# A change to a kernel

A Trainium2 kernel in raw Bass. Each change is traced through the code before it is run; then its result is given, and at the end why.

## The inputs

The reference program's inputs, by name, type and shape:

~~~text
r_dense_x: float32 [512, 128]
ids: int32 [512, 26]
tbl_0: float32 [1250, 128]
tbl_1: float32 [12500, 128]
tbl_2: float32 [1250, 128]
tbl_3: float32 [1000, 128]
tbl_4: float32 [1250, 128]
tbl_5: float32 [1250, 128]
tbl_6: float32 [125000, 128]
tbl_7: float32 [12500, 128]
tbl_8: float32 [1250, 128]
tbl_9: float32 [1000, 128]
tbl_10: float32 [1000, 128]
tbl_11: float32 [1250, 128]
tbl_12: float32 [1000, 128]
tbl_13: float32 [12500, 128]
tbl_14: float32 [12500, 128]
tbl_15: float32 [12500, 128]
tbl_16: float32 [12500, 128]
tbl_17: float32 [1250, 128]
tbl_18: float32 [12500, 128]
tbl_19: float32 [12500, 128]
tbl_20: float32 [1250, 128]
tbl_21: float32 [1250, 128]
tbl_22: float32 [1000, 128]
tbl_23: float32 [1250, 128]
tbl_24: float32 [1250, 128]
tbl_25: float32 [1000, 128]
W_top1: float32 [479, 512]
b_top1: float32 [512]
W_top2: float32 [512, 256]
b_top2: float32 [256]
W_top3: float32 [256, 1]
~~~

## The kernel

This version passes the check below. Lines that stand in the diff are not repeated here, as marked.

~~~python
from contextlib import ExitStack
import concourse.bass as bass
from concourse import mybir
F32 = mybir.dt.float32
F32R = mybir.dt.float32r
I32 = mybir.dt.int32
ALU = mybir.AluOpType
ACT = mybir.ActivationFunctionType
P = 128
TILES = 4
BATCH = TILES * P
FIELDS = 26
SLOTS = FIELDS + 1
D = 128
VOCAB = [1250, 12500, 1250, 1000, 1250, 1250, 125000, 12500, 1250, 1000, 1000, 1250, 1000,
         12500, 12500, 12500, 12500, 1250, 12500, 12500, 1250, 1250, 1000, 1250, 1250, 1000]
LOOK_FIELDS = [3, 9, 10, 12, 22, 25, 0, 2, 4, 5]
GATHER_FIELDS = [f for f in range(FIELDS) if f not in LOOK_FIELDS]
NL = len(LOOK_FIELDS)
NG = len(GATHER_FIELDS)
DENSE = NL
SLOT_FIELDS = LOOK_FIELDS + [FIELDS] + GATHER_FIELDS
CHUNKS = [-(-VOCAB[f] // P) for f in LOOK_FIELDS]
MAX_CHUNKS = max(CHUNKS)
CHUNK_KINDS = sorted(set(CHUNKS))
# ... lines 26 to 46 stand in the diff
H2 = 256
N1 = H1 // P
N2 = H2 // P
HALF = N1 // 2
JQ = P // 4
QB = JQ // 2
PACKS = [
    (16, 0, [(1, 0, 11), (0, 1, 16)]),
    (8, 0, [(1, 0, 8), (0, 1, 8)]),
    (4, 0, [(8, 8, 3), (1, 0, 4), (0, 1, 4)]),
    (24, 16, [(1, 0, 3), (0, 1, 8)]),
    (2, 0, [(4, 4, 6), (1, 0, 2), (0, 1, 2)]),
    (1, 0, [(2, 2, 13)]),
    (26, 24, [(0, 1, 2)]),
]
PACK_ENDS = [0, 2, 6]
DOTS = [(16, 11, 1), (4, 12, 3), (1, 3, len(PACKS))]
def pack_order():
    order = []
    for g0, f0, dims in PACKS:
        box = [(f0, g0)]
        for step_g, step_f, count in dims:
            box = [(f + n * step_f, g + n * step_g) for f, g in box for n in range(count)]
        order += box
    return order
PAIRS = SLOTS * (SLOTS - 1) // 2
assert sorted(pack_order()) == [(f, g) for f in range(SLOTS) for g in range(f + 1, SLOTS)]
PAIR_CHUNKS = -(-PAIRS // P)
def pack_count(dims):
    n = 1
    for _, _, count in dims:
        n *= count
    return n
for _c, _end in enumerate(PACK_ENDS):
    assert sum(pack_count(dims) for _, _, dims in PACKS[:_end + 1]) >= min(PAIRS, (_c + 1) * P)
def turn_index(t, g):
    return 1 + t * NGROUPS + g
def build(nc, ids_gather, ids_look, x, tables, looks, w1, b1, w2, b2, w3, out):
    with ExitStack() as ctx:
        def sb(name, shape, dt=F32):
            return ctx.enter_context(nc.sbuf_tensor(name, shape, dt))
        def sem(name):
            return ctx.enter_context(nc.semaphore(name))
        ident = sb("ident", [P, P])
        zeros = sb("zeros", [P, P])
        row_ids = sb("row_ids", [P, len(CHUNK_KINDS), MAX_CHUNKS])
        minus_ids = sb("minus_ids", [P, len(CHUNK_KINDS), MAX_CHUNKS])
        ids_rows = sb("ids_rows", [P, TILES * NG], I32)
        ids_wide = sb("ids_wide", [P, WIDE_HELD, 2 * BATCH], I32)
        with nc.sbuf_tensor("table", [P, ARENA, D], F32) as table:
            pass
        low = sb("low", [P, ARENA, D], F32R)
# ... lines 99 to 108 stand in the diff
        w1_sb = sb("w1_sb", [P, PAIR_CHUNKS + 1, H1])
        w2_sb = sb("w2_sb", [P, N1, H2])
        w3_sb = sb("w3_sb", [P, N2])
        b1_sb = sb("b1_sb", [P, N1])
        b2_sb = sb("b2_sb", [P, N2])
        h1 = sb("h1", [P, N1, P])
        h2 = sb("h2", [P, N2, P])
        y = sb("y", [1, BATCH])
        turn_ps = ctx.enter_context(nc.psum_tensor("turn_ps", [P, 2, 512], F32))
        gram_ps = ctx.enter_context(nc.psum_tensor("gram_ps", [P, 2, 512], F32))
# ... lines 119 to 138 stand in the diff
        gram_done = sem("gram_done")
        dots_ready = sem("dots_ready")
        pairs_packed = sem("pairs_packed")
        pairs_turned = sem("pairs_turned")
        pairs_saved = [sem("pairs_saved_act"), sem("pairs_saved_dve")]
        h1_done = sem("h1_done")
        h1_saved = [sem("h1_saved_dve"), sem("h1_saved_act")]
        h2_done = sem("h2_done")
        h2_saved = [sem("h2_saved_dve"), sem("h2_saved_act")]
        y_done = sem("y_done")
        y_saved = sem("y_saved")
        out_landed = sem("out_landed")
        def part(arena, i):
            return arena[:, PLACE[i]:PLACE[i] + CHUNKS[i], :]
        def kind(j):
            return CHUNK_KINDS.index(STEPS[j])
        def h1_cols(n):
            return look_ps[:, 2 + n // HALF, (n % HALF) * P:(n % HALF + 1) * P]
# ... lines 157 to 170 stand in the diff
            def table_dma(i):
                if FREED_BY[i] is not None:
                    sp.wait_ge(step_used, STEP0[FREED_BY[i] + 1])
# ... lines 174 to 181 stand in the diff
            table_dma(3)
# ... lines 183 to 201 stand in the diff
        def _(pool):
            for n, chunks in enumerate(CHUNK_KINDS):
                nc.gpsimd.iota(row_ids[:, n, 0:chunks], pattern=[[1, chunks]], base=0, channel_multiplier=chunks,
                               allow_small_or_imprecise_dtypes=True).then_inc(consts_ready, 1)
            nc.gpsimd.memset(ident[:], 0.0).then_inc(blank, 1)
            pool.wait_ge(blank, 1)
            nc.gpsimd.affine_select(out=ident[:], in_=ident[:], compare_op=ALU.not_equal, fill=1.0, base=0,
# ... lines 209 to 406 stand in the diff
                dve.wait_ge(gram_done, t + 1)
                done = at = 0
                for piece, (first, count, until) in enumerate(DOTS):
                    products = gram_ps[:, :, 0:QB * SLOTS].rearrange("p h (q g) -> p g h q", g=SLOTS)
                    nc.vector.transpose(dots[:, first:first + count, :], products[:, first:first + count]
                                        ).then_inc(dots_ready, 1)
                    dve.wait_ge(dots_ready, t * len(DOTS) + piece + 1)
                    for m in range(done, until):
                        g, f, dims = PACKS[m]
                        n = pack_count(dims)
                        src = bass.AP(tensor=dots[:].tensor, offset=g * 32 + f,
                                      ap=[[SLOTS * 32, P]] + [[32 * step_g + step_f, count]
                                                              for step_g, step_f, count in dims])
                        names = "abc"[:len(dims)]
                        dst = pairs[:, at:at + n]
                        if len(dims) > 1:
                            dst = dst.rearrange(f"p ({' '.join(names)}) -> p {' '.join(names)}",
                                                **{a: d[2] for a, d in zip(names, dims)})
                        ins = copy(dst, src)
                        if m in PACK_ENDS:
                            ins.then_inc(pairs_packed, 1)
                        at += n
                    done = until
            def save_pairs(t):
                dve.wait_ge(pairs_turned, (t + 1) * PAIR_CHUNKS)
                copy(pairs_t[:, 2, :], turned_pairs(2)).then_inc(pairs_saved[1], 1)
            def save_h1(t):
                dve.wait_ge(h1_done, t * 2 + 1)
                for n in range(HALF):
                    nc.vector.tensor_scalar(h1[:, n, :], h1_cols(n), b1_sb[:, n:n + 1],
                                            0.0, ALU.add, ALU.max).then_inc(h1_saved[0], 1)
            def save_h2(t):
                dve.wait_ge(h2_done, t * 2 + 1)
                nc.vector.tensor_scalar(h2[:, 0, :], look_ps[:, 0, 0:P], b2_sb[:, 0:1], 0.0, ALU.add,
                                        ALU.max).then_inc(h2_saved[0], 1)
            nc.vector.memset(zeros[:], 0.0).then_inc(zeros_ready, 1)
            nc.vector.memset(pairs[:, PAIRS:], 0.0)
            dve.wait_ge(consts_ready, len(CHUNK_KINDS))
# ... lines 445 to 456 stand in the diff
                make_low(2 * j + 1)
# ... lines 458 to 465 stand in the diff
                save_pairs(t)
                save_h1(t)
                save_h2(t)
        @block.scalar
        def _(act):
            copy = nc.scalar.copy
# ... lines 472 to 485 stand in the diff
                                     bias=minus_ids[:, kind(j), k:k + 1]).then_inc(apart_ready, 1)
                act.wait_ge(apart_ready, m + 1)
                nc.scalar.activation(onehot[:, q % RING, :], apart[:], ACT.Relu, bias=1.0, scale=-1.0
# ... lines 489 to 504 stand in the diff
                act.wait_ge(turned, n + 1)
                copy(tile_vecs(t, slice(s, s + GROUP)),
                     turn_ps[:, n % 2, :].rearrange("p (s b o) -> p b s o", s=GROUP, o=2)).then_inc(turn_saved, 1)
            def save_pairs(t):
                for c in range(2):
                    act.wait_ge(pairs_turned, t * PAIR_CHUNKS + c + 1)
                    copy(pairs_t[:, c, :], turned_pairs(c)).then_inc(pairs_saved[0], 1)
            def save_h1(t):
                act.wait_ge(h1_done, t * 2 + 2)
                for n in range(HALF, N1):
                    nc.scalar.activation(h1[:, n, :], h1_cols(n), ACT.Relu,
                                         bias=b1_sb[:, n:n + 1]).then_inc(h1_saved[1], 1)
            def save_h2(t):
                act.wait_ge(h2_done, t * 2 + 2)
                nc.scalar.activation(h2[:, 1, :], look_ps[:, 1, 0:P], ACT.Relu,
                                     bias=b2_sb[:, 1:2]).then_inc(h2_saved[1], 1)
# ... lines 521 to 580 stand in the diff
            save_y(3)
def kernel(**inputs):
    import numpy as np
    import concourse.bacc as bacc
    from concourse.bass_utils import run_bass_kernel_spmd
    row_of = {}
    for i in range(SLOTS):
        for j in range(i + 1, SLOTS):
            row_of[i, j] = len(row_of)
    order = [row_of[tuple(sorted((SLOT_FIELDS[f], SLOT_FIELDS[g])))] for f, g in pack_order()]
    w1_in = np.asarray(inputs["W_top1"])
    w1 = np.zeros(((PAIR_CHUNKS + 1) * P, H1), w1_in.dtype)
    w1[:PAIRS] = w1_in[np.array(order)]
    w1[PAIR_CHUNKS * P:] = w1_in[PAIRS:]
    ids = np.asarray(inputs["ids"])
    arrays = {
        "ids_gather": ids[:, GATHER_FIELDS].reshape(TILES, P, NG).transpose(1, 0, 2).reshape(P, -1),
        "ids_look": ids[:, LOOK_FIELDS].T.reshape(-1),
        "x": inputs["r_dense_x"],
        "w1": w1.reshape(PAIR_CHUNKS + 1, P, H1).transpose(1, 0, 2).reshape(P, -1),
        "b1": np.asarray(inputs["b_top1"]).reshape(N1, P).T,
        "w2": inputs["W_top2"],
        "b2": np.asarray(inputs["b_top2"]).reshape(N2, P).T,
        "w3": np.asarray(inputs["W_top3"]).reshape(N2, P).T,
    }
    for i, f in enumerate(LOOK_FIELDS):
        rows = np.asarray(inputs[f"tbl_{f}"])
        padded = np.zeros((CHUNKS[i] * P, D), rows.dtype)
        padded[:VOCAB[f]] = rows
        arrays[f"tbl_{f}"] = padded
    for f in GATHER_FIELDS:
        arrays[f"tbl_{f}"] = inputs[f"tbl_{f}"]
    nc = bacc.Bacc("TRN2", target_bir_lowering=False, num_devices=1)
    given, dram = {}, {}
    for name, a in arrays.items():
        given[f"{name}_dram"] = np.ascontiguousarray(a)
        dram[name] = nc.dram_tensor(f"{name}_dram", given[f"{name}_dram"].shape,
                                    mybir.dt.from_np(given[f"{name}_dram"].dtype), kind="ExternalInput").ap()
    out = nc.dram_tensor("out_dram", (BATCH, 1), F32, kind="ExternalOutput").ap()
    build(nc, dram["ids_gather"], dram["ids_look"], dram["x"], {f: dram[f"tbl_{f}"] for f in GATHER_FIELDS},
          [dram[f"tbl_{f}"] for f in LOOK_FIELDS], dram["w1"], dram["b1"], dram["w2"], dram["b2"], dram["w3"], out)
    result = run_bass_kernel_spmd(nc, [given], core_ids=[0])
    return result.results[0]["out_dram"]
~~~

## The check

Each version is built for the chip and then run in the instruction-level simulator with its race detector on. The run must end, and the outputs must be finite and agree with the reference within bounds. A version can fail by a data race, a semaphore race, a deadlock, NaN or inf, wrong values, a read of memory that it has not written, or a refusal by the build. The simulator fills memory that was never written with NaN and refuses most reads of bytes that still belong to an earlier tile.

## Change 1, to the kernel above

~~~diff
--- before.py
+++ after.py
@@ -26,21 +26,23 @@
 COUPLES = NL // 2
 STEPS = [CHUNKS[2 * j] for j in range(COUPLES)]
 STEP0 = [sum(STEPS[:j]) for j in range(COUPLES + 1)]
-ACT_STEPS = [1, 1, 1, 2, 2]
+ACT_STEPS = [0, 1, 1, 1, 1]
 DVE_STEPS = [STEPS[j] - ACT_STEPS[j] for j in range(COUPLES)]
 DVE_STEP0 = [sum(DVE_STEPS[:j]) for j in range(COUPLES + 1)]
 ACT_STEP0 = [sum(ACT_STEPS[:j]) for j in range(COUPLES + 1)]
-RING = 6
+RING = 8
 WIDE_HELD = 2
-HEAD_STEPS = 4
-CODE_SHIFT = 9
+HEAD = 4
 assert all(CHUNKS[2 * j] == CHUNKS[2 * j + 1] for j in range(COUPLES))
-ARENA = 48
-PLACE = [0, 8, 16, 24, 32, 40, 0, 10, 20, 30]
-FREED_BY = [None] * 6 + [0, 1, 1, 2]
-for _i in range(6, NL):
-    _last = max(f for f in range(6) if PLACE[f] < PLACE[_i] + CHUNKS[_i] and PLACE[_i] < PLACE[f] + CHUNKS[f])
+assert STEPS[0] <= RING
+ARENA = 68
+PLACE = [0, 8, 16, 24, 32, 40, 48, 58, 0, 10]
+FREED_BY = [None] * 8 + [0, 1]
+for _i in range(8, NL):
+    _last = max(f for f in range(8) if PLACE[f] < PLACE[_i] + CHUNKS[_i] and PLACE[_i] < PLACE[f] + CHUNKS[f])
     assert FREED_BY[_i] == _last // 2
+HELD = 2
+PASSES = TILES // HELD
 GROUP = 4
 NGROUPS = NG // GROUP
 H1 = 512
@@ -99,10 +101,11 @@
         high = sb("high", [P, ARENA, D], F32R)
         onehot = sb("onehot", [P, RING, 2 * BATCH], F32R)
         apart = sb("apart", [P, 2 * BATCH])
-        rows = sb("rows", [P, TILES * NG, D])
+        rows = sb("rows", [P, HELD * NG, D])
         x_rows = sb("x_rows", [P, TILES, D])
         dense = sb("dense", [P, BATCH])
-        vecs = sb("vecs", [P, BATCH // 2, SLOTS, 2])
+        vecs = sb("vecs", [P, HELD * P // 2, SLOTS, 2])
+        known = sb("known", [P, (BATCH - HELD * P) // 2, NL + 1, 2])
         dots = sb("dots", [P, SLOTS, 32])
         pairs = sb("pairs", [P, PAIR_CHUNKS * P])
         pairs_t = sb("pairs_t", [P, PAIR_CHUNKS, P])
@@ -119,20 +122,26 @@
         look_ps = ctx.enter_context(nc.psum_tensor("look_ps", [P, 4, 512], F32))
         ids_landed = sem("ids_landed")
         wide_landed = [sem(f"wide_landed{j}") for j in range(COUPLES)]
+        wide_first_landed = sem("wide_first_landed")
+        table_first_landed = sem("table_first_landed")
         table_landed = [sem(f"table_landed{i}") for i in range(NL)]
         x_landed, w1_landed, w2_landed, small_landed = sem("x_landed"), sem("w1_landed"), sem("w2_landed"), sem("small_landed")
-        rows_landed = [[sem(f"rows_landed{t}_{g}") for g in range(NGROUPS)] for t in range(TILES)]
+        rows_landed = [[sem(f"rows_landed{h}_{g}") for g in range(NGROUPS)] for h in range(HELD)]
         blank = sem("blank")
         consts_ready = sem("consts_ready")
         zeros_ready = sem("zeros_ready")
-        minus_ready = sem("minus_ready")
         high_ready = sem("high_ready")
         low_ready = sem("low_ready")
         hot_dve = sem("hot_dve")
         hot_act = sem("hot_act")
+        hot_first = sem("hot_first")
+        high_first = sem("high_first")
+        low_first = sem("low_first")
         apart_ready = sem("apart_ready")
+        minus_ready = sem("minus_ready")
         step_used = sem("step_used")
         look_saved = sem("look_saved")
+        known_saved = sem("known_saved")
         last_look_saved = sem("last_look_saved")
         turned = sem("turned")
         turn_saved = sem("turn_saved")
@@ -157,14 +166,20 @@
         def turned_pairs(c):
             return look_ps[:, 1 - c % 2, (2 + c // 2) * P:(3 + c // 2) * P]
         def tile_vecs(t, slots):
-            return vecs[:, t * P // 2:(t + 1) * P // 2, slots, :]
+            h = t % HELD
+            return vecs[:, h * P // 2:(h + 1) * P // 2, slots, :]
+        def head_part(arena):
+            return arena[:, PLACE[0]:PLACE[0] + HEAD, :]
+        def rest_part(arena):
+            return arena[:, PLACE[0] + HEAD:PLACE[0] + CHUNKS[0], :]
         block = ctx.enter_context(nc.Block())
         @block.sync
         def _(sp):
             def wide_dma(j):
                 if j >= WIDE_HELD:
                     sp.wait_ge(hot_dve, DVE_STEP0[j - WIDE_HELD + 1])
-                    sp.wait_ge(hot_act, ACT_STEP0[j - WIDE_HELD + 1])
+                    if ACT_STEP0[j - WIDE_HELD + 1] > 0:
+                        sp.wait_ge(hot_act, ACT_STEP0[j - WIDE_HELD + 1])
                 sp.dma_start(ids_wide[:, j % WIDE_HELD, :],
                              ids_look[j * 2 * BATCH:(j + 1) * 2 * BATCH].rearrange("(o n) -> o n", o=1)
                              .to_broadcast([P, 2 * BATCH])).then_inc(wide_landed[j], 16)
@@ -174,8 +189,14 @@
                 sp.dma_start(part(table, i), looks[i].rearrange("(p k) d -> p k d", p=P)
                              ).then_inc(table_landed[i], 16)
             sp.dma_start(ids_rows[:], ids_gather).then_inc(ids_landed, 16)
-            wide_dma(0)
-            table_dma(0)
+            first_table = looks[0].rearrange("(p k) d -> p k d", p=P)
+            first_ids = ids_look[0:2 * BATCH].rearrange("(f n) -> f n", f=2)
+            sp.dma_start(ids_wide[:, 0, 0:BATCH], first_ids[0:1].to_broadcast([P, BATCH])
+                         ).then_inc(wide_first_landed, 16)
+            sp.dma_start(head_part(table), first_table[:, 0:HEAD]).then_inc(table_first_landed, 16)
+            sp.dma_start(rest_part(table), first_table[:, HEAD:]).then_inc(table_landed[0], 16)
+            sp.dma_start(ids_wide[:, 0, BATCH:], first_ids[1:2].to_broadcast([P, BATCH])
+                         ).then_inc(wide_landed[0], 16)
             table_dma(1)
             wide_dma(1)
             table_dma(2)
@@ -183,19 +204,19 @@
             sp.dma_start(x_rows[:], x.rearrange("(t p) d -> p t d", p=P)).then_inc(x_landed, 16)
             table_dma(4)
             table_dma(5)
+            table_dma(6)
             wide_dma(2)
-            table_dma(6)
-            wide_dma(3)
             table_dma(7)
             table_dma(8)
+            wide_dma(3)
+            table_dma(9)
             wide_dma(4)
-            table_dma(9)
             sp.dma_start(w1_sb[:].rearrange("p c n -> p (c n)"), w1).then_inc(w1_landed, 16)
             sp.dma_start(b1_sb[:], b1).then_inc(small_landed, 16)
             sp.dma_start(b2_sb[:], b2).then_inc(small_landed, 16)
             sp.dma_start(w3_sb[:], w3).then_inc(small_landed, 16)
             sp.dma_start(w2_sb[:], w2.rearrange("(n p) m -> p n m", p=P)).then_inc(w2_landed, 16)
-            sp.wait_ge(y_saved, TILES)
+            sp.wait_ge(y_saved, TILES + 1)
             sp.dma_start(out.rearrange("b o -> o b"), y[:]).then_inc(out_landed, 16)
             sp.wait_ge(out_landed, 16)
         @block.gpsimd
@@ -209,198 +230,181 @@
                                     pattern=[[-1, P]], channel_multiplier=1).then_inc(consts_ready, 1)
             pool.wait_ge(ids_landed, 16)
             for t in range(TILES):
+                h = t % HELD
                 for i in range(NG):
+                    if t >= HELD and i % GROUP == 0:
+                        pool.wait_ge(turned, turn_index(t - HELD, i // GROUP) + 1)
                     nc.gpsimd.indirect_dma_start(
-                        rows[:, t * NG + i, :], None, tables[GATHER_FIELDS[i]],
+                        rows[:, h * NG + i, :], None, tables[GATHER_FIELDS[i]],
                         bass.IndirectOffsetOnAxis(ap=ids_rows[:, t * NG + i:t * NG + i + 1], axis=0)
-                    ).then_inc(rows_landed[t][i // GROUP], 16)
+                    ).then_inc(rows_landed[h][i // GROUP], 16)
         @block.tensor
         def _(pe):
+            def first_look_up(f):
+                head = HEAD if f == 0 else 1
+                order = [(name, k) for name in ("high", "low") for k in range(head)]
+                order += [(name, k) for k in range(head, STEPS[0]) for name in ("high", "low")]
+                for name, k in order:
+                    if name == "high":
+                        pe.wait_ge(hot_first if f == 0 else hot_dve, k + 1)
+                    if f == 0 and k == 0:
+                        pe.wait_ge(high_first if name == "high" else low_first, 1)
+                    if k == head or f == 1 and k == 0:
+                        pe.wait_ge(high_ready if name == "high" else low_ready, f + 1)
+                    weights = part(high if name == "high" else low, f)[:, k, :]
+                    mm = nc.tensor.matmul(look_ps[:, f, :], weights, onehot[:, k, f * BATCH:(f + 1) * BATCH],
+                                          start=(name == "high" and k == 0),
+                                          stop=(name == "low" and k == STEPS[0] - 1))
+                    if f == 1 and name == "low":
+                        mm.then_inc(step_used, 1)
             def look_up(j):
                 if j >= 2:
                     pe.wait_ge(look_saved, j - 1)
-                head = HEAD_STEPS if j == 0 else 1
-                order = [(f, name, k) for name in ("high", "low") for f in range(2) for k in range(head)]
-                order += [(f, name, k) for k in range(head, STEPS[j]) for f in range(2) for name in ("high", "low")]
-                for f, name, k in order:
-                    i = 2 * j + f
-                    if f == 0 and name == "high":
-                        if k < DVE_STEPS[j]:
-                            pe.wait_ge(hot_dve, DVE_STEP0[j] + k + 1)
-                        else:
-                            pe.wait_ge(hot_act, ACT_STEP0[j] + k - DVE_STEPS[j] + 1)
-                    if k == 0:
-                        pe.wait_ge(high_ready if name == "high" else low_ready, i + 1)
-                    weights = part(high if name == "high" else low, i)[:, k, :]
-                    mm = nc.tensor.matmul(look_ps[:, j % 2 * 2 + f, :], weights,
-                                          onehot[:, (STEP0[j] + k) % RING, f * BATCH:(f + 1) * BATCH],
-                                          start=(name == "high" and k == 0),
-                                          stop=(name == "low" and k == STEPS[j] - 1))
-                    if f == 1 and name == "low":
-                        mm.then_inc(step_used, 1)
-                    if j == COUPLES - 1 and f == 1 and name == "low" and k % 2 == 1 and k < 2 * NGROUPS:
-                        turn(0, k // 2)
+                for k in range(STEPS[j]):
+                    if k < DVE_STEPS[j]:
+                        pe.wait_ge(hot_dve, DVE_STEP0[j] + k + 1)
+                    else:
+                        pe.wait_ge(hot_act, ACT_STEP0[j] + k - DVE_STEPS[j] + 1)
+                    for f in range(2):
+                        for name in ("high", "low"):
+                            i = 2 * j + f
+                            if k == 0:
+                                pe.wait_ge(high_ready if name == "high" else low_ready, i + 1)
+                            weights = part(high if name == "high" else low, i)[:, k, :]
+                            mm = nc.tensor.matmul(look_ps[:, j % 2 * 2 + f, :], weights,
+                                                  onehot[:, (STEP0[j] + k) % RING, f * BATCH:(f + 1) * BATCH],
+                                                  start=(name == "high" and k == 0),
+                                                  stop=(name == "low" and k == STEPS[j] - 1))
+                    mm.then_inc(step_used, 1)
+                    if j == COUPLES - 1 and k % 2 == 1 and k < 2 * NGROUPS:
+                        pe.wait_ge(turn_saved, turn_index(0, k // 2) - 1)
+                        pe.wait_ge(rows_landed[0][k // 2], 16 * GROUP)
+                        turn(turn_index(0, k // 2), 0, k // 2)
             def turn_x():
                 pe.wait_ge(x_landed, 16)
                 for i in range(TILES):
                     mm = nc.tensor.transpose(turn_ps[:, 0, i * P:(i + 1) * P], x_rows[:, i, :], ident[:])
                 mm.then_inc(turned, 1)
-            def turn(t, g):
-                n = turn_index(t, g)
-                pe.wait_ge(turn_saved, n - 1)
-                pe.wait_ge(rows_landed[t][g], 16 * GROUP)
+            def turn(n, h, g):
                 for i in range(GROUP):
                     mm = nc.tensor.transpose(turn_ps[:, n % 2, i * P:(i + 1) * P],
-                                             rows[:, t * NG + g * GROUP + i, :], ident[:])
+                                             rows[:, h * NG + g * GROUP + i, :], ident[:])
                 mm.then_inc(turned, 1)
-            def gram(t, b):
-                if b == 0:
-                    pe.wait_ge(turn_saved, turn_index(t, NGROUPS - 1) + 1)
-                    if t > 0:
-                        pe.wait_ge(dots_ready, t * len(DOTS))
-                for q in range(QB):
-                    for j in range(4):
-                        s = t * P + j * JQ + b * QB + q
-                        v = vecs[:, s // 2, :, s % 2]
-                        mm = nc.tensor.matmul(gram_ps[32 * j:32 * j + SLOTS, b, q * SLOTS:(q + 1) * SLOTS],
-                                              v, v, start=True, stop=True)
-                if b == 1:
-                    mm.then_inc(gram_done, 1)
-            def layer1_dense(t):
-                if t > 0:
-                    pe.wait_ge(h1_saved[0], t * HALF)
-                    pe.wait_ge(h1_saved[1], t * HALF)
+            def turn_second(r, g):
+                pe.wait_ge(turn_saved, r * (HELD * NGROUPS) + turn_index(1, g) - 1)
+                pe.wait_ge(rows_landed[1][g], r * (16 * GROUP) + 16 * GROUP)
+                turn(turn_index(1, g), 1, g)
+            def turn_next(g):
+                pe.wait_ge(turn_saved, turn_index(2, g) - 1)
+                pe.wait_ge(rows_landed[0][g], PASSES * (16 * GROUP))
+                turn(turn_index(2, g), 0, g)
+            def gram(h):
+                for b in range(2):
+                    for q in range(QB):
+                        for j in range(4):
+                            s = h * P + j * JQ + b * QB + q
+                            v = vecs[:, s // 2, :, s % 2]
+                            mm = nc.tensor.matmul(gram_ps[32 * j:32 * j + SLOTS, b, q * SLOTS:(q + 1) * SLOTS],
+                                                  v, v, start=True, stop=True)
+                mm.then_inc(gram_done, 1)
+            def layer1_dense(r, h):
                 for n in range(N1):
                     nc.tensor.matmul(h1_cols(n), w1_sb[:, PAIR_CHUNKS, n * P:(n + 1) * P],
-                                     dense[:, t * P:(t + 1) * P], start=(n % HALF == 0), stop=False,
-                                     skip_group_check=True)
-            def turn_pairs(t, c):
-                pe.wait_ge(pairs_packed, t * PAIR_CHUNKS + c + 1)
-                if c == 1 and t > 0:
-                    pe.wait_ge(y_saved, t)
+                                     dense[:, bass.ds(r * (HELD * P) + h * P, P)],
+                                     start=(n % HALF == 0), stop=False, skip_group_check=True)
+            def turn_pairs(r, h, c):
+                pe.wait_ge(pairs_packed, r * (HELD * PAIR_CHUNKS) + h * PAIR_CHUNKS + c + 1)
+                if c == 1:
+                    pe.wait_ge(y_saved, r * HELD + h + 1)
                 if c == 2:
-                    pe.wait_ge(pairs_saved[0], t * 2 + 1)
+                    pe.wait_ge(pairs_saved[0], r * (HELD * 2) + h * 2 + 1)
                 nc.tensor.transpose(turned_pairs(c), pairs[:, c * P:(c + 1) * P], ident[:]).then_inc(pairs_turned, 1)
-            def layer1_pairs(t, c):
+            def layer1_pairs(r, h, c):
                 if c < 2:
-                    pe.wait_ge(pairs_saved[0], t * 2 + c + 1)
+                    pe.wait_ge(pairs_saved[0], r * (HELD * 2) + h * 2 + c + 1)
                 else:
-                    pe.wait_ge(pairs_saved[1], t + 1)
+                    pe.wait_ge(pairs_saved[1], r * HELD + h + 1)
                 for n in range(N1):
                     mm = nc.tensor.matmul(h1_cols(n), w1_sb[:, c, n * P:(n + 1) * P],
                                           pairs_t[:, c, :], start=False, stop=(c == PAIR_CHUNKS - 1),
                                           skip_group_check=True)
                     if c == PAIR_CHUNKS - 1 and n % HALF == HALF - 1:
                         mm.then_inc(h1_done, 1)
-            def layer2(t, m):
+            def layer1(r, h):
+                turn_pairs(r, h, 0)
+                turn_pairs(r, h, 1)
+                layer1_pairs(r, h, 0)
+                turn_pairs(r, h, 2)
+                layer1_pairs(r, h, 1)
+                layer1_pairs(r, h, 2)
+            def layer2(r, h, m):
                 for n in range(N1):
                     if m == 0:
-                        pe.wait_ge(h1_saved[n // HALF], t * HALF + n % HALF + 1)
+                        pe.wait_ge(h1_saved[n // HALF], r * (HELD * HALF) + h * HALF + n % HALF + 1)
                     mm = nc.tensor.matmul(look_ps[:, m, 0:P], w2_sb[:, n, m * P:(m + 1) * P],
                                           h1[:, n, :], start=(n == 0), stop=(n == N1 - 1))
                 mm.then_inc(h2_done, 1)
-            def layer3(t):
-                if t > 0:
-                    pe.wait_ge(y_saved, t)
+            def layer3(r, h):
                 for m in range(N2):
-                    pe.wait_ge(h2_saved[m], t + 1)
+                    pe.wait_ge(h2_saved[m], r * HELD + h + 1)
                     mm = nc.tensor.matmul(look_ps[0:1, 0, P:2 * P], w3_sb[:, m:m + 1], h2[:, m, :],
                                           start=(m == 0), stop=(m == N2 - 1))
                 mm.then_inc(y_done, 1)
-            def keep_clock(count):
-                for _ in range(count):
-                    nc.tensor.matmul(look_ps[:, 1, 0:P], zeros[:], zeros[:], start=True, stop=True)
             pe.wait_ge(zeros_ready, 1)
             for b in range(2):
                 for q in range(0, QB, 4):
                     nc.tensor.matmul(gram_ps[:, b, q * SLOTS:(q + 4) * SLOTS], zeros[:], zeros[:, 0:4 * SLOTS],
                                      start=True, stop=True)
-            for _ in range(CODE_SHIFT):
-                nc.tensor.matmul(gram_ps[:, 0, 0:4 * SLOTS], zeros[:], zeros[:, 0:4 * SLOTS], start=True, stop=True)
-            look_up(0)
+            first_look_up(0)
+            first_look_up(1)
             pe.wait_ge(consts_ready, len(CHUNK_KINDS) + 1)
             turn_x()
             for j in range(1, COUPLES):
                 look_up(j)
-            turn(1, 0)
-            pe.wait_ge(look_saved, COUPLES)
             pe.wait_ge(last_look_saved, 1)
-            gram(0, 0)
-            turn(1, 1)
             pe.wait_ge(w1_landed, 16)
-            layer1_dense(0)
-            gram(0, 1)
-            turn(1, 2)
-            turn(1, 3)
-            turn_pairs(0, 0)
-            turn_pairs(0, 1)
-            layer1_pairs(0, 0)
-            turn_pairs(0, 2)
-            layer1_pairs(0, 1)
-            layer1_pairs(0, 2)
-            gram(1, 0)
             pe.wait_ge(w2_landed, 16)
-            layer2(0, 0)
-            layer2(0, 1)
-            gram(1, 1)
-            turn(2, 0)
-            layer1_dense(1)
-            layer3(0)
-            turn_pairs(1, 0)
-            turn_pairs(1, 1)
-            turn(2, 1)
-            layer1_pairs(1, 0)
-            turn_pairs(1, 2)
-            turn(2, 2)
-            layer1_pairs(1, 1)
-            layer1_pairs(1, 2)
-            turn(2, 3)
-            layer2(1, 0)
-            gram(2, 0)
-            layer2(1, 1)
-            layer1_dense(2)
-            gram(2, 1)
-            layer3(1)
-            turn(3, 0)
-            keep_clock(2)
-            turn_pairs(2, 0)
-            turn_pairs(2, 1)
-            layer1_pairs(2, 0)
-            turn_pairs(2, 2)
-            layer1_pairs(2, 1)
-            layer1_pairs(2, 2)
-            turn(3, 1)
-            layer2(2, 0)
-            layer2(2, 1)
-            turn(3, 2)
-            layer1_dense(3)
-            layer3(2)
-            turn(3, 3)
-            gram(3, 0)
-            gram(3, 1)
-            keep_clock(3)
-            turn_pairs(3, 0)
-            turn_pairs(3, 1)
-            layer1_pairs(3, 0)
-            turn_pairs(3, 2)
-            layer1_pairs(3, 1)
-            layer1_pairs(3, 2)
-            layer2(3, 0)
-            layer2(3, 1)
-            layer3(3)
+            with pe.Fori(0, PASSES - 1) as r:
+                pe.wait_ge(look_saved, r + COUPLES)
+                pe.wait_ge(turn_saved, r * (HELD * NGROUPS) + turn_index(1, 0))
+                gram(0)
+                layer1_dense(r, 0)
+                layer1(r, 0)
+                turn_second(r, 0)
+                layer2(r, 0, 0)
+                turn_second(r, 1)
+                layer2(r, 0, 1)
+                turn_second(r, 2)
+                turn_second(r, 3)
+                layer3(r, 0)
+                pe.wait_ge(look_saved, r * 2 + COUPLES)
+                pe.wait_ge(turn_saved, r * (HELD * NGROUPS) + turn_index(2, 0))
+                gram(1)
+                layer1_dense(r, 1)
+                layer1(r, 1)
+                layer2(r, 1, 0)
+                layer2(r, 1, 1)
+                layer3(r, 1)
+                for g in range(NGROUPS):
+                    turn_next(g)
         @block.vector
         def _(dve):
             copy = nc.vector.tensor_copy
+            def subtract(out, a, b):
+                return nc.vector.tensor_tensor(out, a, b.bitcast(F32), ALU.subtract)
             def make_low(i):
                 dve.wait_ge(high_ready, i + 1)
-                nc.vector.tensor_tensor(part(low, i), part(table, i), part(high, i).bitcast(F32), ALU.subtract
-                                        ).then_inc(low_ready, 1)
+                subtract(part(low, i), part(table, i), part(high, i)).then_inc(low_ready, 1)
+            def make_first_hot(f, k0, k1):
+                for k in range(k0, k1):
+                    cols = slice(f * BATCH, (f + 1) * BATCH)
+                    nc.vector.tensor_scalar(onehot[:, k, cols], ids_wide[:, 0, cols], row_ids[:, kind(0), k:k + 1],
+                                            None, ALU.is_equal).then_inc(hot_first if f == 0 else hot_dve, 1)
             def make_hot(j, k):
                 if k == 0:
                     dve.wait_ge(wide_landed[j], 16)
                 q = STEP0[j] + k
-                if q >= RING:
-                    dve.wait_ge(step_used, q - RING + 1)
+                dve.wait_ge(step_used, q - RING + 1)
                 nc.vector.tensor_scalar(onehot[:, q % RING, :], ids_wide[:, j % WIDE_HELD, :],
                                         row_ids[:, kind(j), k:k + 1], None, ALU.is_equal).then_inc(hot_dve, 1)
             def pack(t):
@@ -445,12 +449,17 @@
             for n, chunks in enumerate(CHUNK_KINDS):
                 nc.vector.tensor_scalar(minus_ids[:, n, 0:chunks], row_ids[:, n, 0:chunks], -1.0, None, ALU.mult
                                         ).then_inc(minus_ready, 1)
-            for k in range(HEAD_STEPS):
-                make_hot(0, k)
-            make_low(0)
+            dve.wait_ge(wide_first_landed, 16)
+            make_first_hot(0, 0, HEAD)
+            dve.wait_ge(high_first, 1)
+            subtract(head_part(low), head_part(table), head_part(high)).then_inc(low_first, 1)
+            make_first_hot(0, HEAD, STEPS[0])
+            dve.wait_ge(high_ready, 1)
+            subtract(rest_part(low), rest_part(table), rest_part(high)).then_inc(low_ready, 1)
+            dve.wait_ge(wide_landed[0], 16)
+            make_first_hot(1, 0, HEAD)
             make_low(1)
-            for k in range(HEAD_STEPS, DVE_STEPS[0]):
-                make_hot(0, k)
+            make_first_hot(1, HEAD, STEPS[0])
             for j in range(1, COUPLES):
                 make_low(2 * j)
                 make_hot(j, 0)
@@ -458,8 +467,9 @@
                 for k in range(1, DVE_STEPS[j]):
                     make_hot(j, k)
             dve.wait_ge(step_used, STEP0[COUPLES])
-            copy(vecs[:, :, NL - 1, :], look_ps[:, (COUPLES - 1) % 2 * 2 + 1, :].rearrange("p (b o) -> p b o", o=2)
-                 ).then_inc(last_look_saved, 1)
+            results = look_ps[:, (COUPLES - 1) % 2 * 2 + 1, :].rearrange("p (b o) -> p b o", o=2)
+            copy(vecs[:, :, NL - 1, :], results[:, 0:HELD * P // 2]).then_inc(last_look_saved, 1)
+            copy(known[:, :, NL - 1, :], results[:, HELD * P // 2:]).then_inc(last_look_saved, 1)
             dve.wait_ge(small_landed, 48)
             for t in range(TILES):
                 pack(t)
@@ -472,14 +482,12 @@
             def make_high(i):
                 act.wait_ge(table_landed[i], 16)
                 copy(part(high, i), part(table, i)).then_inc(high_ready, 1)
-            def make_hot(j, n):
-                k = DVE_STEPS[j] + n
+            def make_hot(j):
+                k = DVE_STEPS[j]
                 q = STEP0[j] + k
-                m = ACT_STEP0[j] + n
-                if n == 0:
-                    act.wait_ge(wide_landed[j], 16)
-                if q >= RING:
-                    act.wait_ge(step_used, q - RING + 1)
+                m = ACT_STEP0[j]
+                act.wait_ge(wide_landed[j], 16)
+                act.wait_ge(step_used, q - RING + 1)
                 if m > 0:
                     act.wait_ge(hot_act, m)
                 nc.scalar.activation(apart[:], ids_wide[:, j % WIDE_HELD, :], ACT.Abs,
@@ -489,16 +497,30 @@
                                      ).then_inc(hot_act, 1)
             def save_look(j):
                 act.wait_ge(step_used, STEP0[j + 1])
+                fields = 2 if j < COUPLES - 1 else 1
                 b = j % 2 * 2
+                results = look_ps[:, b:b + fields, :].rearrange("p f (b o) -> p b f o", o=2)
+                slots = slice(2 * j, 2 * j + fields)
+                mine = copy(vecs[:, :, slots, :], results[:, 0:HELD * P // 2])
+                if j == COUPLES - 1:
+                    mine.then_inc(look_saved, 1)
+                later = copy(known[:, :, slots, :], results[:, HELD * P // 2:])
                 if j < COUPLES - 1:
-                    copy(vecs[:, :, 2 * j:2 * j + 2, :], look_ps[:, b:b + 2, :].rearrange("p f (b o) -> p b f o", o=2)
-                         ).then_inc(look_saved, 1)
+                    later.then_inc(look_saved, 1)
                 else:
-                    copy(vecs[:, :, 2 * j, :], look_ps[:, b, :].rearrange("p (b o) -> p b o", o=2)).then_inc(look_saved, 1)
+                    later.then_inc(known_saved, 1)
             def save_x():
                 act.wait_ge(turned, 1)
                 copy(dense[:], turn_ps[:, 0, :])
-                copy(vecs[:, :, DENSE, :], turn_ps[:, 0, :].rearrange("p (b o) -> p b o", o=2)).then_inc(turn_saved, 1)
+                turned_x = turn_ps[:, 0, :].rearrange("p (b o) -> p b o", o=2)
+                copy(vecs[:, :, DENSE, :], turned_x[:, 0:HELD * P // 2])
+                copy(known[:, :, DENSE, :], turned_x[:, HELD * P // 2:]).then_inc(turn_saved, 1)
+            def place_known(t):
+                act.wait_ge(gram_done, t - HELD + 1)
+                act.wait_ge(known_saved, 1)
+                act.wait_ge(last_look_saved, 2)
+                at = (t - HELD) * P // 2
+                copy(tile_vecs(t, slice(0, NL + 1)), known[:, at:at + P // 2]).then_inc(look_saved, 1)
             def save_turn(t, g):
                 n = turn_index(t, g)
                 s = NL + 1 + g * GROUP
@@ -521,60 +543,61 @@
             def save_y(t):
                 act.wait_ge(y_done, t + 1)
                 copy(y[:, t * P:(t + 1) * P], look_ps[0:1, 0, P:2 * P]).then_inc(y_saved, 1)
+            act.wait_ge(zeros_ready, 1)
+            nc.scalar.activation(y[:, 0:P], zeros[0:1, :], ACT.Relu).then_inc(y_saved, 1)
             act.wait_ge(minus_ready, len(CHUNK_KINDS))
-            nc.scalar.activation(y[:, 0:MAX_CHUNKS], minus_ids[0:1, 0, 0:1].to_broadcast([1, MAX_CHUNKS]), ACT.Abs)
-            make_high(0)
+            act.wait_ge(table_first_landed, 16)
+            copy(head_part(high), head_part(table)).then_inc(high_first, 1)
+            act.wait_ge(table_landed[0], 16)
+            copy(rest_part(high), rest_part(table)).then_inc(high_ready, 1)
             make_high(1)
             make_high(2)
             make_high(3)
-            make_hot(0, 0)
             save_look(0)
+            make_hot(1)
             make_high(4)
             make_high(5)
-            make_hot(1, 0)
             save_x()
             save_look(1)
+            make_hot(2)
             make_high(6)
-            make_hot(2, 0)
             make_high(7)
             save_look(2)
+            make_hot(3)
             make_high(8)
-            make_hot(3, 0)
-            make_hot(3, 1)
             make_high(9)
             save_look(3)
-            make_hot(4, 0)
+            make_hot(4)
             save_turn(0, 0)
-            make_hot(4, 1)
             save_turn(0, 1)
             save_turn(0, 2)
             save_turn(0, 3)
             save_look(4)
+            act.wait_ge(small_landed, 48)
+            save_pairs(0)
+            save_h1(0)
             save_turn(1, 0)
-            act.wait_ge(small_landed, 48)
             save_turn(1, 1)
+            save_h2(0)
             save_turn(1, 2)
             save_turn(1, 3)
-            save_pairs(0)
-            save_h1(0)
-            save_h2(0)
-            save_turn(2, 0)
             save_y(0)
+            place_known(2)
             save_pairs(1)
-            save_turn(2, 1)
-            save_turn(2, 2)
             save_h1(1)
-            save_turn(2, 3)
             save_h2(1)
             save_y(1)
-            save_turn(3, 0)
+            for g in range(NGROUPS):
+                save_turn(2, g)
+            place_known(3)
             save_pairs(2)
             save_h1(2)
+            save_turn(3, 0)
             save_turn(3, 1)
             save_h2(2)
             save_turn(3, 2)
+            save_turn(3, 3)
             save_y(2)
-            save_turn(3, 3)
             save_pairs(3)
             save_h1(3)
             save_h2(3)
~~~

### Trace

1. Hunks in order.
   - Constants: `ACT_STEPS = [0, 1, 1, 1, 1]`, `RING = 8`, `ARENA = 68`, new `PLACE` and `FREED_BY`, `HELD = 2`, `PASSES = 2`.
   - Buffers: `rows` and `vecs` shrink to two tiles. `known` is new and holds the 11 known slots of tiles 2 and 3.
   - Semaphores: first-load ones, `known_saved`, and `rows_landed` per held tile.
   - Helpers and SP: `tile_vecs` by `t % HELD`, table 0 and ids 0 in two loads each, reordered DMAs, a final wait of `TILES + 1`.
   - Pool: gathers reuse `rows`, behind `turned`.
   - PE: `first_look_up`, a new `look_up`, and a `Fori` over passes. Waits on `dots_ready`, `h1_saved` and some `y_saved` go.
   - DVE: split first work; the last look copy is split over `vecs` and `known`.
   - ACT: split saves, `place_known`, an early `y` write, a new order.

2. Shapes. Fields 3, 9, 10, 12, 22, 25 have 8 chunks and fields 0, 2, 4, 5 have 10. `STEPS` = [8,8,8,10,10], `STEP0` = [0,8,16,24,34,44]. Part 8 (0 to 9) overlaps parts 0 and 1, freed by couple 0. Part 9 (10 to 19) overlaps parts 1 and 2, freed by couple 1. `FREED_BY` agrees. Changed SBUF per partition: before 49152 + 24576 + 32768 + 55296 = 161792 bytes; after 69632 + 32768 + 16384 + 27648 + 11264 = 157696. Space shrinks.

3. First lookup. Does any read precede its write? For f=0, high k=0..3 waits `hot_first` 1..4 and `high_first`, and low waits `low_first`. At k=4 it waits `high_ready` and `low_ready` 1. For f=1, k=0 waits `hot_dve` 1 and ready values 2. `step_used` rises only at f=1 low, so a ring slot is freed after both halves. DVE at j=1, k=0 has q=8 and waits 1. `wide_dma(2)` waits `hot_dve` 8, which follows the f=0 reads in the DVE queue. Closed by `if f == 1 and name == "low"`.

4. Later lookups. ACT `make_hot(1)` has q=15 and waits `step_used` 8. `make_hot(3)` has q=33 and waits 26, needing only k=0,1 of couple 3, whose `make_high(6)` and `make_high(7)` are issued earlier. `make_hot(4)` has q=43 and waits 36, met at k=1 of couple 4 before `turn(0,0)`. SP's `table_dma(9)` waits 16 and needs nothing queued after it. No cycle appears.

5. Gathers. Does sharing `rows_landed[0][g]` between tiles 0 and 2 let a wait pass early? The second set waits `turned` at `turn_index(0, g) + 1`, so PE has already passed the 64 wait and read the rows. The second wait is `PASSES * 64` = 128, the full count. Closed by the Pool wait. Tile 3 waits in the same way on `turn_index(1, g) + 1`.

6. The PE loop. With r = 0, 1 as the constants require, `turn_second` waits 4+g and 12+g. `turn_next` waits 8+g, and in r=1 it repeats harmlessly: `gram(1)` in that pass waited `turn_saved` 8+9 = 17, so every ACT read of `turn_ps` is over. The range convention of `pe.Fori(0, PASSES - 1)` is not printed; two trips are what every other count needs. The verdict does not rest on it.

7. Removed waits. `gram(1)` overwrites `gram_ps`; PE has first waited `pairs_packed` 3, which follows all three DVE transposes. `layer1_dense` overwrites banks 2 and 3 after `layer2` waited all `h1_saved`. For `layer3`, the previous y read is covered by `turn_pairs` c=1 waiting `y_saved` r*2+h+1; the early ACT write supplies the extra 1, making tile 1 wait for `save_y(0)`. These close.

8. `vecs` reuse. `place_known(2)` waits `gram_done` 1 and `place_known(3)` waits 2, each before the matching `save_turn` calls in ACT order. PE waits `look_saved` 6 and 7 in r=1. `known` is complete through `known_saved` 1 and `last_look_saved` 2. Closed.

9. Do the split last saves still release their PSUM banks? Couple 4 has `j % 2 * 2` = 0, so f=0 is in bank 0 and f=1 in bank 1. ACT runs `mine = copy(vecs..., results[:, 0:HELD * P // 2])`, then `mine.then_inc(look_saved, 1)`, bringing it to 5. Only afterwards does it run `later = copy(known..., results[:, HELD * P // 2:])`, which reads bank 0 columns 256 to 511 and raises `known_saved`.
   PE in r=0 waits `look_saved` 5, `last_look_saved` 1 and `turn_saved` 5; the last comes from `save_turn(0, 3)`, before `save_look(4)`. None covers `later`.

10. First later PE write to bank 1: `turn_pairs(0,0,0)`, columns 256 to 383. The DVE `known` copy reads bank 1 columns 256 to 511, but `pairs_packed` 1 is raised by DVE after that copy, behind several waits in its FIFO. The Trainium skill's PSUM page calls the VectorE queue strict FIFO; its Vector page adds the pipeline flush between operations. No fault is shown in bank 1.

11. First later PE write to bank 0: `turned_pairs(1)` is `look_ps[:, 0, 256:384]`. Its waits are `pairs_packed` 2 and `y_saved` 1. `y_saved` 1 is the ACT `Relu` on `y` near the start, long before `later`. `pairs_packed` comes from DVE, whose `pack(0)` waits `small_landed` (a DMA), `gram_done` (PE) and `dots_ready` (DVE). No link in that chain comes from ACT after `mine`. `pairs_saved[0]` would carry it, but it is waited only for `layer1_pairs` and c=2, after the c=1 transpose has been issued.
    So ACT's read of bank 0 columns 256 to 511 and PE's write of 256 to 383 overlap with no path between them. Can `known_saved` provide it? Its only wait is in `place_known`, on ACT itself. The previous code released `look_saved` after a single copy of the whole bank, so it had no such gap. The Trainium skill's PSUM page requires semaphore guarding by bank and quadrant, and calls a TensorE write against a ScalarE read there a collision.

12. In time, `gram(0)` and the first packs lie between the two accesses, so `later` would normally finish first and values would likely be right. The ordering is still absent.

13. Ranking: no deadlock, unwritten read or refusal was found. The unordered bank 0 pair, `later` in `save_look(4)` against `turn_pairs(0, 0, 1)`, is the one fault found and holds whatever the schedule. A race detector that follows semaphore order should report it. The forecast is a data race; the remaining doubt is a detector that looks only at accesses overlapping in time.

Verdict before the run: it fails with a data race (chance of passing: 27 in 100).

### Result

The version failed with a data race.

~~~text
PsumBankConflict: PSUM bank conflict (core 0): PE WRITE(look_ps) and the earlier Activation READ(look_ps) both use PSUM bank 4, partitions 0-31, and nothing orders them: the earlier instruction is Activation instruction #37 and engine PE is only synchronized with Activation instructions through #36.
Prior Instruction I-1275 : ACT TensorCopy out=[dt.float32@known_set+16:[[2816, 128], [22, 128], [1, 2]]] in=[dt.float32@look_ps_set+256:[[2048, 128], [1, 256]]]  update:S[known_saved]++1
Current Instruction I-738 :  PE Matmult wait:S[y_saved]>=1 out=[dt.float32@look_ps_set+256:[[2048, 128], [1, 128]]] in=[dt.float32@ident_set:[[128, 128], [1, 128]], dt.float32@pairs_set+128:[[384, 128], [1, 128]]] start_tensor_calc=True stop_tensor_calc=True is_transpose=True tile_size=(128, 128) tile_position=(0, 0)  update:S[pairs_turned]++1
~~~

## Trying a fix

Step 11 found this fault. Activation #37 is `later` in `save_look(4)`; PE's I-738 is `turn_pairs(0, 0, 1)`. With two banks each in `turn_ps` and `gram_ps`, bank 4 is `look_ps` bank 0. `known_saved` marks that read's completion, so PE must wait for it.

~~~diff
--- before.py
+++ after.py
@@ -363,4 +363,5 @@
                 look_up(j)
             pe.wait_ge(last_look_saved, 1)
+            pe.wait_ge(known_saved, 1)
             pe.wait_ge(w1_landed, 16)
             pe.wait_ge(w2_landed, 16)
~~~

PE enters its loop only after `later` has finished reading bank 0, so the transpose is ordered behind it. `save_look(4)` needs only lookups and turns that PE issues earlier, so the wait closes no cycle. The count is 1, raised once. Bank 1 stays ordered through `pairs_packed`, which DVE raises after its `known` copy. No space changes. The remaining risk is a second fault in the loop, including the unprinted range convention of `Fori`. Chance of passing: 83 in 100.

The patched version deadlocked.

~~~text
DeadlockException: Deadlock detected!
simulate(): machine quiescent with 29 timeline(s) still parked — deadlock:
  core 0 I-1159: parked on SemWait { wait: SyncWait { sync_type: semaphore, id: 148, ant_name: Some("gram_done"), wait_mode: sem_ge_imm, wait_value: Some(3), wait_reg: None }, receive_overhead_ns: 7 }
  core 0 I-1161: parked on DeviceAcquire { device: Engine { engine: DVE, component: WAIT_STAGE }, role: OTHER, parts: DeviceParts { mask: 65535, mode: 0 } }
  core 0 I-1162: parked on DeviceAcquire { device: Engine { engine: DVE, component: WAIT_STAGE }, role: OTHER, parts: DeviceParts { mask: 65535, mode: 0 } }
  core 0 I-1164: parked on DeviceAcquire { device: Engine { engine: DVE, component: WAIT_STAGE }, role: OTHER, parts: DeviceParts { mask: 65535, mode: 0 } }
[cut]
~~~

### A second try, on top of the first

The first patch's cause stands: the bank 4 message is gone, and a deadlock it hid shows. DVE I-1159 waits `gram_done` 3, the wait of `pack(2)`; the listing is cut, so PE's state is unseen. Each PE pass raises `gram_done` twice, so 3 needs `r` = 1. Were that pass entered, its opening waits would be met: `look_saved` 6 by five `save_look` calls and `place_known(2)`, `turn_saved` 13 by `save_turn(2, 3)`, after `turn_next` has turned all four groups. So the second pass likely never begins. `pe.Fori(0, PASSES - 1)` is `Fori(0, 1)`, one trip if the end is exclusive. Step 6 left that convention open. Two trips need an end of `PASSES`; DVE, ACT and the final `y_saved` wait already count four tiles.

~~~diff
--- before.py
+++ after.py
@@ -366,5 +366,5 @@
             pe.wait_ge(w1_landed, 16)
             pe.wait_ge(w2_landed, 16)
-            with pe.Fori(0, PASSES - 1) as r:
+            with pe.Fori(0, PASSES) as r:
                 pe.wait_ge(look_saved, r + COUPLES)
                 pe.wait_ge(turn_saved, r * (HELD * NGROUPS) + turn_index(1, 0))
~~~

With an exclusive end the loop takes `r` = 0 and 1, and `gram_done` reaches 4. The second pass's `look_saved` and `turn_saved` waits are met by ACT's calls for tiles 2 and 3, and the repeated `turn_next` finds its counts reached. An inclusive end would instead give a third pass and hang, but then the observed stop would have no explanation in the printed counts. A race or wrong value first reached at `r` = 1 remains possible. Chance of passing: 80 in 100.

The patched version passed the check.

The patched version passes, so both faults are cured; it was not run on a chip. The runs bear out two trips for `Fori(0, PASSES)`. The `known_saved` wait stands earlier than bank 0 needs: `gram(0)`, `layer1_dense(0, 0)` and the c=0 transpose no longer may overlap `later`, although they use other banks. A wait at c=1 in `turn_pairs` would keep that overlap. The change's two-tile buffers and loop remain.

## Why change 1 failed

By the Trainium skill's PSUM page, two engines on one bank and quadrant need semaphore ordering. Before the change, the single copy of the bank released `look_saved`. A chip could raise `PSUM_COLLISION` and read wrong data if the accesses overlapped; the work between them makes that unlikely.

The second rule is a count: a wait that needs a loop's second trip is never met if the loop makes one.

The trace in hindsight. Steps 9 and 11 decided the first fault. The first run settles the doubt left in step 13: the check objects to the missing order itself.

Step 6's "With r = 0, 1 as the constants require" is false for the failing version. The passing `Fori(0, PASSES)` cannot make three trips: at r=2 PE's opening wait would be for `turn_saved` 21, which ends at 17. The end is therefore exclusive, and `Fori(0, PASSES - 1)` ran r=0 alone. Step 13's "no deadlock" falls with it, as the second run showed. So does step 12's "values would likely be right": with one trip `y_saved` never reaches `TILES + 1`, and the output is not written. The waits that steps 6 and 8 give for r=1 are not reached in the failing version; they belong to the passing one. Step 6 admitted that the range convention was not printed, but the "two trips" were then taken as given.

To carry over. When one copy out of a PSUM bank is split in two and the release semaphore stays on the first half, look for the next access by another engine to that bank and quadrant, and check that it is ordered after the second half too, by its own wait or through other waits. Check a loop's end bound against the trips that its semaphore counts need.
